# A change to a kernel

A Trainium2 kernel in raw Bass. Each change is traced through the code before it is run; then its result is given, and at the end why.

## The inputs

From the reference program:

~~~python
kernel_name = 'mk_perceiver_d1_seqx_r4_b5b664'
~~~

The reference program's inputs, by name, type and shape:

~~~text
x: float32 [64, 64, 256]
ctx_768: float32 [64, 256, 192]
L0_xattn_Wq: float32 [256, 512]
L0_xattn_Wk: float32 [192, 512]
L0_xattn_Wv: float32 [192, 512]
L0_xattn_Wo: float32 [512, 256]
L0_xattn_bo: float32 [256]
L0_attn_Wq: float32 [256, 256]
L0_attn_bq: float32 [256]
L0_attn_Wk: float32 [256, 256]
L0_attn_bk: float32 [256]
L0_attn_Wv: float32 [256, 256]
L0_attn_bv: float32 [256]
L0_attn_Wo: float32 [256, 256]
L0_attn_bo: float32 [256]
L0_attn_rw: float32 [16, 16, 64]
L0_ffn_router_w: float32 [256, 8]
L0_ffn_w_in: float32 [8, 256, 256]
L0_ffn_b_in: float32 [8, 256]
L0_ffn_w_out: float32 [8, 256, 256]
L0_ffn_b_out: float32 [8, 256]
~~~

## The kernel

This version passes the check below. Parts that the changes do not touch are left out, as marked.

~~~python
from contextlib import ExitStack
import concourse.bass as bass
from concourse import mybir
F32 = mybir.dt.float32
F32R = mybir.dt.float32r
U32 = mybir.dt.uint32
ALU = mybir.AluOpType
ACT = mybir.ActivationFunctionType
AX = mybir.AxisListType
P = 128
BANK = 512
LN_EPS = 1e-5
PHI_EPS = 1e-6
def after(engine, semaphore, value):
    if isinstance(value, int) and value <= 0:
        return
    engine.wait_ge(semaphore, value)
def settle(nc, semaphore, value, scratch):
    nc.vector.wait_ge(semaphore, value)
# ... lines 20 to 26 stand in the diff
    DH = 64
    SCALE = DH ** -0.5
    TB = P // NQ
    NT = NB // TB
    UT = 2
    NU = NT // UT
    UTOK = UT * P
    CB = TB * NC // P
    JT = NC // P
    HP = INNER // P
    KD = D // P
    DR = DC - P
    assert NQ == DH == DR == 64 and HP * P == BANK and CB * P == BANK
    x_tiles = x.rearrange("(t b) q d -> (b q) t d", b=TB)
    ctx_tiles = ctx_in.rearrange("(t b) (j p) d -> t p (b j) d", b=TB, p=P)
    with ExitStack() as stack:
        def sb(name, shape, dt=F32):
            return stack.enter_context(nc.sbuf_tensor(name, shape, dt))
        def sem(name):
            return stack.enter_context(nc.semaphore(name))
        raw = sb("xa_raw", [P, 8, BANK])
# ... lines 48 to 57 left out
        ones_rows = sb("ones_rows", [P, P], F32R)
# ... lines 59 to 70 left out
        minus_half = sb("xa_minus_half", [P, UT, 1])
# ... lines 72 to 83 left out
        score_ps = stack.enter_context(nc.psum_tensor("score_ps", [P, 4, BANK], F32))
        proj_ps = stack.enter_context(nc.psum_tensor("proj_ps", [P, 3, BANK], F32))
        turn_ps = stack.enter_context(nc.psum_tensor("turn_ps", [P, BANK], F32))
# ... lines 87 to 89 left out
        w_hi_done = sem("w_hi_done")
        w_lo_done = sem("w_lo_done")
        consts_done = sem("xa_consts_done")
        ident_zeroed = sem("ident_zeroed")
        ident_done = sem("ident_done")
        rows_zeroed = sem("xa_rows_zeroed")
# ... lines 96 to 107 left out
        rstd_done = sem("xa_rstd_done")
# ... lines 109 to 120 left out
        pt_full = sem("pt_full")
        pt_even_done = sem("pt_even_done")
        pt_odd_done = sem("pt_odd_done")
        o_full = sem("o_full")
        oT_hi_done = sem("oT_hi_done")
# ... lines 126 to 131 stand in the diff
        VALUE_BANK = [2, 0, 1, 2]
        WEIGHTS = 6
        block = stack.enter_context(nc.Block())
        @block.sync
        def _(sp):
            def load_ctx(t, buf):
                src = ctx_tiles[bass.ds(t, 1), :, :, :].rearrange("a p m d -> p (a m) d")
                sp.dma_start(ctx_nat[buf][:, :, 0:DC], src).then_inc(ctx_here[buf], 16)
                sp.dma_start(ctx_nat[buf][:, :, DC:2 * P], src[:, :, P:DC]).then_inc(ctx_here[buf], 16)
            def load_x(u):
                sp.dma_start(xres[:, bass.ds(UT * u, UT), :], x_tiles[:, bass.ds(UT * u, UT), :]).then_inc(x_here, 16)
            load_x(0)
            load_ctx(0, 0)
            sp.dma_start(raw[:, 0:2, :], Wq.rearrange("(k p) n -> p k n", p=P)).then_inc(w_in, 16)
            for r, w in ((2, Wk), (4, Wv)):
                sp.dma_start(raw[:, r, :], w[0:P, :]).then_inc(w_in, 16)
                for half in range(2):
                    sp.dma_start(raw[half * DR:(half + 1) * DR, r + 1, :], w[P:DC, :]).then_inc(w_in, 16)
            sp.dma_start(raw[:, 6:8, :].rearrange("p a (b n) -> p (a b) n", b=2),
                         Wo.rearrange("(k p) n -> p k n", p=P)).then_inc(w_in, 16)
            for row in (0, 32):
                sp.dma_start(bo_raw[row:row + 1, :], bo.rearrange("(a n) -> a n", a=1)).then_inc(w_in, 16)
# ... lines 154 to 159 stand in the diff
                    load_ctx(UT * u + a, a)
            with sp.Fori(1, NU - 1) as u:
                loads(u)
                sp.wait_ge(x_here, 16 * u + 16)
                load_x(u + 1)
            loads(NU - 1)
        @block.gpsimd
        def _(pool):
            nc.gpsimd.memset(ident[:, :], 0.0).then_inc(ident_zeroed, 1)
            pool.wait_ge(ident_zeroed, 1)
            nc.gpsimd.affine_select(out=ident[:, :], in_=ident[:, :], compare_op=ALU.not_equal, fill=1.0,
                                    base=0, pattern=[[-1, P]], channel_multiplier=1).then_inc(ident_done, 1)
            pool.wait_ge(ident_done, 1)
            def rstd_of(u):
                pool.wait_ge(var_done, u + 1)
                nc.gpsimd.tensor_tensor(rstd[:, :, :], var_eps[:, :, :], minus_half[:, :, :], ALU.pow
                                        ).then_inc(rstd_done, 1)
            def normalise(t):
                for b in range(TB):
                    pool.wait_ge(inv_done, TB * t + b + 1)
                    nc.gpsimd.tensor_tensor(probs[:, b, :, :], probs[:, b, :, :],
                                            inv_sum[:, b, :].unsqueeze(2).to_broadcast([P, HP, NC]), ALU.mult
                                            ).then_inc(probs_done, 1)
            pool.wait_ge(consts_done, CONSTS)
            rstd_of(0)
            with pool.Fori(0, NU - 1) as u:
                normalise(UT * u)
                rstd_of(u + 1)
                normalise(UT * u + 1)
            for a in range(UT):
                normalise(UT * (NU - 1) + a)
        W_IN = 16 * 10
        weights = [(wq_hi, wq_lo, 0), (wk_hi, wk_lo, 2), (wv_hi, wv_lo, 4)]
# ... lines 193 to 197 left out
        def _(act):
            def ctxT_of(t):
                act.wait_ge(ctx_turned, 2 * t + 1)
                nc.scalar.activation(ctxT_hi[:, :], proj_ps[:, CTX_BANK[0], :], ACT.Copy).then_inc(ctxT_hi_done, 1)
                act.wait_ge(ctx_turned, 2 * t + 2)
                nc.scalar.activation(ctxT_rest[:, :], proj_ps[:, CTX_BANK[1], :], ACT.Copy).then_inc(ctxT_hi_done, 1)
            def kT_of(t, hp):
                act.wait_ge(k_full, HP * t + hp + 1)
                nc.scalar.activation(kT_hi[:, hp, :], proj_ps[:, KEY_BANK[hp], :], ACT.Copy).then_inc(kT_hi_done, 1)
            def v_of(t, buf, m):
                act.wait_ge(v_full, CB * t + m + 1)
                nc.scalar.activation(v_nat[buf][:, m, :], proj_ps[:, VALUE_BANK[m], :], ACT.Copy).then_inc(v_even_done, 1)
# ... lines 210 to 213 left out
            def q_of(u, g):
                act.wait_ge(q_full, 2 * u + g + 1)
                src = turn_ps[:, :].rearrange("p (c i) -> p c i", i=NQ)
                for h in range(2):
                    rows = slice(h * DH, (h + 1) * DH)
                    dst = q_hi[rows, 2 * g:2 * g + 2, :, h * NQ:(h + 1) * NQ].rearrange("p a c i -> p (a c) i")
                    nc.scalar.activation(dst, src[rows], ACT.Copy, scale=SCALE).then_inc(q_hi_done, 1)
# ... lines 221 to 225 left out
            def probsT_of(t, g):
                act.wait_ge(pt_full, 4 * t + g + 1)
                nc.scalar.activation(probsT[:, g, :], turn_ps[:, :], ACT.Copy).then_inc(pt_even_done, 1)
            def oT_of(t):
                for b in range(TB):
                    act.wait_ge(o_full, TB * t + b + 1)
                    for h in range(2):
                        rows = slice(h * DH, (h + 1) * DH)
                        src = score_ps[rows, b, :].rearrange("p (a n) -> p a n", n=P)[:, :, h * NQ:(h + 1) * NQ]
                        nc.scalar.activation(oT_hi[rows, :, b * NQ:(b + 1) * NQ], src, ACT.Copy).then_inc(oT_hi_done, 1)
            act.wait_ge(w_in, W_IN)
            for hi, lo, src in weight_views():
                nc.scalar.activation(hi, src, ACT.Copy).then_inc(w_hi_done, 1)
            act.wait_ge(consts_done, CONSTS)
            act.wait_ge(rows_zeroed, 2)
            for row in (0, 32):
                nc.scalar.activation(bo_rows[row:row + 1, :], bo_raw[row:row + 1, :], ACT.Copy).then_inc(w_hi_done, 1)
# ... lines 243 to 252 left out
            def tile(u, a, last):
                t = UT * u + a
                nxt = (a + 1) % 2
                more = not (last and a == 1)
                if more:
                    ctxT_of(t + 1)
                for hp in range(HP):
                    exp_of(t, 0, hp)
                if not last and a == 1:
                    xnT_of(u + 1)
                if more:
                    kT_of(t + 1, 0)
                exp_of(t, 1, 0)
                if more:
                    kT_of(t + 1, 1)
                if not last and a == 1:
                    q_of(u + 1, 0)
                exp_of(t, 1, 1)
                if more:
                    kT_of(t + 1, 2)
                exp_of(t, 1, 2)
                exp_of(t, 1, 3)
                if more:
                    kT_of(t + 1, 3)
                if not last and a == 1:
                    q_of(u + 1, 1)
                if more:
                    v_of(t + 1, nxt, 0)
                probsT_of(t, 0)
                if more:
# ... lines 283 to 289 stand in the diff
            tile(NU - 1, 1, True)
        @block.vector
        def _(dve):
            def moments_of(u):
                for a in range(UT):
                    dve.wait_ge(x_here, 16 * u + 16)
                    nc.vector.bn_stats(stats[:, a, :], slot(xres, UT * u + a)).then_inc(stats_done, 1)
# ... lines 297 to 301 left out
            def xn_of(u):
                dve.wait_ge(rstd_done, u + 1)
                for a in range(UT):
                    nc.vector.tensor_scalar(xn[:, a:a + 1, :], slot(xres, UT * u + a), moments[:, a, 0:1], rstd[:, a, :],
                                            ALU.subtract, ALU.mult).then_inc(xn_done, 1)
            def ctxT_of(t):
                dve.wait_ge(ctxT_hi_done, 2 * t + 1)
                nc.vector.tensor_tensor(ctxT_lo[:, :], proj_ps[:, CTX_BANK[0], :], ctxT_hi[:, :].bitcast(F32), ALU.subtract
                                        ).then_inc(ctxT_done, 1)
                dve.wait_ge(ctxT_hi_done, 2 * t + 2)
                nc.vector.tensor_tensor(ctxT_rest[DR:P, :], proj_ps[DR:P, CTX_BANK[1], :], ctxT_rest[DR:P, :].bitcast(F32),
                                        ALU.subtract).then_inc(ctxT_done, 1)
            def kT_of(t, hp):
                dve.wait_ge(kT_hi_done, HP * t + hp + 1)
                nc.vector.tensor_tensor(kT_lo[:, hp, :], proj_ps[:, KEY_BANK[hp], :], kT_hi[:, hp, :].bitcast(F32),
                                        ALU.subtract).then_inc(kT_done, 1)
# ... lines 318 to 325 left out
            def q_of(u, g):
                src = turn_ps[:, :].rearrange("p (c i) -> p c i", i=NQ)
                for h in range(2):
                    rows = slice(h * DH, (h + 1) * DH)
                    part = [q[rows, 2 * g:2 * g + 2, :, h * NQ:(h + 1) * NQ].rearrange("p a c i -> p (a c) i")
                            for q in (q_hi, q_lo)]
                    dve.wait_ge(q_hi_done, 4 * u + 2 * g + h + 1)
                    nc.vector.scalar_tensor_tensor(out=part[1], in0=src[rows], scalar=SCALE, in1=part[0].bitcast(F32),
                                                   op0=ALU.mult, op1=ALU.subtract).then_inc(q_done, 1)
# ... lines 335 to 345 left out
            def oT_of(t):
                for b in range(TB):
                    for h in range(2):
                        rows = slice(h * DH, (h + 1) * DH)
                        cols = slice(b * NQ, (b + 1) * NQ)
                        src = score_ps[rows, b, :].rearrange("p (a n) -> p a n", n=P)[:, :, h * NQ:(h + 1) * NQ]
                        dve.wait_ge(oT_hi_done, 2 * TB * t + 2 * b + h + 1)
                        nc.vector.tensor_tensor(oT_lo[rows, :, cols], src, oT_hi[rows, :, cols].bitcast(F32),
                                                ALU.subtract).then_inc(oT_done, 1)
            def x_of(t):
                dve.wait_ge(out_full, t + 1)
                dst = slot(xres, t)
                nc.vector.tensor_tensor(dst, turn_ps[:, 0:D].unsqueeze(1), dst, ALU.add).then_inc(x_done, 1)
            nc.vector.memset(minus_half[:, :, :], -0.5).then_inc(consts_done, 1)
            for rows in (ones_rows, bo_rows):
                nc.vector.memset(rows[:, :].bitcast(F32), 0.0).then_inc(rows_zeroed, 1)
            for q in (q_hi, q_lo):
                nc.vector.memset(q[:, :, :, :].bitcast(F32), 0.0).then_inc(consts_done, 1)
            dve.wait_ge(rows_zeroed, 2)
            for row in (0, 32):
                nc.vector.memset(ones_rows[row:row + 1, :].bitcast(F32), 1.0).then_inc(consts_done, 1)
# ... lines 367 to 369 left out
            for n, (hi, lo, src) in enumerate(weight_views()):
                dve.wait_ge(w_hi_done, n + 1)
                nc.vector.tensor_tensor(lo, src, hi.bitcast(F32), ALU.subtract).then_inc(w_lo_done, 1)
            dve.wait_ge(w_hi_done, WEIGHTS)
            nc.vector.tensor_tensor(bo_rows[32:33, :], bo_raw[32:33, :], bo_rows[32:33, :].bitcast(F32), ALU.subtract
                                    ).then_inc(w_lo_done, 1)
# ... lines 376 to 385 left out
            def tile(u, a, last):
                t = UT * u + a
                nxt = (a + 1) % 2
                more = not (last and a == 1)
                if more:
                    ctxT_of(t + 1)
                max_of(t, 0)
                if not (isinstance(t, int) and t == 0):
                    x_of(t - 1)
                for n in range(1, 4):
                    max_of(t, n)
                if not last and a == 1:
                    xnT_of(u + 1)
                if more:
                    kT_of(t + 1, 0)
                inverse_of(t, 0)
                if more:
                    kT_of(t + 1, 1)
                if not last and a == 1:
                    q_of(u + 1, 0)
                if more:
                    kT_of(t + 1, 2)
                inverse_of(t, 1)
                if more:
                    kT_of(t + 1, 3)
                if not last and a == 1:
                    q_of(u + 1, 1)
                if more:
                    v_of(t + 1, nxt, 1)
                probsT_of(t, 1)
                if not last and a == 0:
                    moments_of(u + 1)
                if more:
                    v_of(t + 1, nxt, 3)
                probsT_of(t, 3)
                if not last and a == 0:
# ... lines 422 to 428 stand in the diff
            tile(NU - 1, 0, True)
            tile(NU - 1, 1, True)
            x_of(NT - 1)
        @block.tensor
        def _(pe):
            def products(out, pairs):
                for n, (w, m) in enumerate(pairs):
                    ins = nc.tensor.matmul(out, w, m, start=n == 0, stop=n == len(pairs) - 1)
                return ins
            def turn_ctx(u, buf):
                t = UT * u + buf
                pe.wait_ge(ctx_here[buf], 32 * u + 32)
                after(pe, v_odd_done, 2 * t)
                for m in range(CB):
                    ins = nc.tensor.transpose(proj_ps[:, CTX_BANK[0], m * P:(m + 1) * P], ctx_nat[buf][:, m, 0:P], ident[:, :])
                ins.then_inc(ctx_turned, 1)
                for m in range(CB):
                    ins = nc.tensor.transpose(proj_ps[:, CTX_BANK[1], m * P:(m + 1) * P], ctx_nat[buf][:, m, P:2 * P], ident[:, :])
                ins.then_inc(ctx_turned, 1)
            def context_pairs(hi, lo, moving_context, cols):
                pairs = [(ctxT_hi, hi[:, 0, :]), (ctxT_lo, hi[:, 0, :]), (ctxT_hi, lo[:, 0, :]),
# ... lines 450 to 475 left out
            def queries(u, g):
# ... lines 477 to 480 left out
                for i in range(2):
                    cols = slice((2 * g + i) * P, (2 * g + i + 1) * P)
# ... lines 483 to 532 left out
            pe.wait_ge(consts_done, CONSTS)
            turn_ctx(0, 0)
            turn_xn(0)
            pe.wait_ge(w_lo_done, WEIGHTS - 1)
# ... lines 537 to 544 left out
            def tile(u, a, last):
                t = UT * u + a
                more = not (last and a == 1)
                if more:
                    turn_ctx(u + (a + 1) // 2, (a + 1) % 2)
                scores(u, a, 0)
                if not (isinstance(t, int) and t == 0):
                    project_out(t - 1)
                for n in range(1, 4):
                    scores(u, a, n)
                if not last and a == 1:
                    turn_xn(u + 1)
                if more:
                    keys(t + 1, 0)
                    keys(t + 1, 1)
                if not last and a == 1:
                    queries(u + 1, 0)
                if more:
                    keys(t + 1, 2)
                    keys(t + 1, 3)
                if not last and a == 1:
                    queries(u + 1, 1)
                for g in range(4):
                    if more:
                        values(t + 1, g)
                    if g == 0 and not last and a == 1:
                        pe.wait_ge(q_done, 4 * u + 8)
                    turn_probs(t, g)
                mix_values(t, a)
            tile(0, 0, False)
            tile(0, 1, False)
            with pe.Fori(1, NU - 1) as u:
                tile(u, 0, False)
                tile(u, 1, False)
# ... lines 579 to 587 stand in the diff
    UTOK = UT * P
    TB = 2
    ROWS = P // TB
    KD = D // P
    HP = H // 2
    GP = HP // KD
    DV = DK + 1
    PAIR = TB * 2 * DV
    assert GP * P == BANK and 2 * F == P and KD * UTOK == BANK
    with ExitStack() as stack:
        def sb(name, shape, dt=F32):
# ... lines 599 to 612 stand in the diff
        moments = sb("moments", [P, UT, 2])
        var_eps = sb("var_eps", [P, UT, 1])
        rstd = sb("rstd", [P, UT, 1])
        minus_half = sb("minus_half", [P, UT, 1])
        xn = sb("xn", [P, UT, D])
        xnT_hi = sb("xnT_hi", [P, KD, UTOK], F32R)
        xnT_lo = sb("xnT_lo", [P, KD, UTOK], F32R)
        qk_hi = [sb(f"{n}_hi", [P, KD, UTOK], F32R) for n in "qk"]
        qk_lo = [sb(f"{n}_lo", [P, KD, UTOK], F32R) for n in "qk"]
        v_ones = sb("v_ones", [P, UT, HP, TB, 2, DV])
        k_feat = sb("k_feat", [P, UT, KD, BANK])
        q_feat = sb("q_feat", [P, HP, UTOK])
        kv = sb("kv", [P, UT, HP, TB, 2, DV])
        den = sb("den", [P, UT, H])
        inv_den = sb("inv_den", [P, UT, H])
        o_nat = sb("o_nat", [P, UT, D])
        oT_hi = sb("oT_hi", [P, UT, KD, P], F32R)
        oT_lo = sb("oT_lo", [P, UT, KD, P], F32R)
        turn_ps = stack.enter_context(nc.psum_tensor("la_turn_ps", [P, BANK], F32))
        q_ps = stack.enter_context(nc.psum_tensor("la_q_ps", [P, BANK], F32))
        k_ps = stack.enter_context(nc.psum_tensor("la_k_ps", [P, BANK], F32))
# ... lines 634 to 645 stand in the diff
        rstd_done = sem("rstd_done")
        xn_done = sem("xn_done")
        xn_turned = sem("xn_turned")
        xnT_hi_done = sem("xnT_hi_done")
        xnT_done = sem("xnT_done")
# ... lines 651 to 660 left out
        den_done = sem("den_done")
        inv_done = sem("inv_done")
        o_done = sem("o_done")
        o_turned = sem("o_turned")
        oT_hi_done = sem("oT_hi_done")
# ... lines 666 to 698 stand in the diff
                act.wait_ge(xn_turned, u + 1)
                nc.scalar.activation(xnT_hi[:, :, :].rearrange("p k n -> p (k n)"), turn_ps[:, :], ACT.Copy
                                     ).then_inc(xnT_hi_done, 1)
            def qk_of(u, i):
                act.wait_ge(qk_full[i], u + 1)
                for k in range(KD):
                    src = (q_ps, k_ps)[i][:, k * UTOK:(k + 1) * UTOK]
                    nc.scalar.activation(qk_hi[i][:, k, :], src, ACT.Identity, bias=bias_cols[:, i, k:k + 1]
                                         ).then_inc(qk_hi_done[i], 1)
            def v_of(u):
                act.wait_ge(v_full, u + 1)
                for a in range(UT):
                    for b in range(TB):
                        rows = slice(b * ROWS, (b + 1) * ROWS)
                        src = ends_ps[rows, a * D:(a + 1) * D].rearrange("p (c h d) -> p c h d", h=2, d=DK)
                        nc.scalar.activation(v_ones[rows, a, :, b, :, 0:DK], src, ACT.Copy).then_inc(v_done, 1)
            def kv_of(t, a):
                act.wait_ge(kv_full, t + 1)
                for h in range(2):
                    rows = slice(h * F, (h + 1) * F)
                    src = sum_ps[rows, :, 0:GP * PAIR].rearrange("p g (c n) -> p g c n", n=2 * DV)[:, :, :, h * DV:(h + 1) * DV]
                    dst = kv[rows, a, :, :, h, :].rearrange("p (g c) b d -> p g (c b) d", g=2)
                    nc.scalar.activation(dst, src, ACT.Copy).then_inc(kv_done, 1)
            def oT_of(t, a):
# ... lines 723 to 740 stand in the diff
                    oT_of(UT * u - 1, 1)
                kv_of(UT * u, 0)
                if not last:
                    xnT_of(u + 1)
                kv_of(UT * u + 1, 1)
# ... lines 746 to 752 left out
            with act.Fori(1, NU - 1) as u:
                unit(u, False, False)
            unit(NU - 1, False, True)
            oT_of(UT * NU - 1, 1)
        @block.vector
        def _(dve):
            def moments_of(u):
                for a in range(UT):
                    nc.vector.bn_stats(stats[:, a, :], slot(xres, UT * u + a)).then_inc(stats_done, 1)
# ... lines 762 to 766 left out
            def xn_of(u):
                dve.wait_ge(rstd_done, u + 1)
                for a in range(UT):
                    nc.vector.tensor_scalar(xn[:, a:a + 1, :], slot(xres, UT * u + a), moments[:, a, 0:1], rstd[:, a, :],
                                            ALU.subtract, ALU.mult).then_inc(xn_done, 1)
# ... lines 772 to 776 left out
            def qk_of(u, i):
                dve.wait_ge(qk_hi_done[i], KD * u + KD)
                for k in range(KD):
                    nc.vector.scalar_tensor_tensor(out=qk_lo[i][:, k, :], in0=(q_ps, k_ps)[i][:, k * UTOK:(k + 1) * UTOK],
                                                   scalar=bias_cols[:, i, k:k + 1], in1=qk_hi[i][:, k, :].bitcast(F32),
                                                   op0=ALU.add, op1=ALU.subtract).then_inc(qk_done[i], 1)
            def feat_of(u, n, dst):
                dve.wait_ge(feat_full, FEATS * u + n + 1)
                nc.vector.tensor_scalar(dst, feat_ps[:, n % 2, :], 0.0, PHI_EPS, ALU.max, ALU.add).then_inc(feat_done, 1)
# ... lines 786 to 790 left out
            def divide(t, a):
                dve.wait_ge(num_full, t + 1)
                for b in range(TB):
                    rows = slice(b * ROWS, (b + 1) * ROWS)
                    src = sum_ps[rows, :, 0:GP * PAIR].rearrange("p g (c b h d) -> p g c b h d", b=TB, h=2, d=DV)
                    nc.vector.tensor_scalar(den[rows, a, :].rearrange("p (g c h) -> p g c h", g=2, h=2),
                                            src[:, :, :, b, :, DK], PHI_EPS, None, ALU.add).then_inc(den_done, 1)
# ... lines 798 to 800 left out
                for b in range(TB):
                    rows = slice(b * ROWS, (b + 1) * ROWS)
                    for g in range(2):
                        src = sum_ps[rows, g, 0:GP * PAIR].rearrange("p (c b h d) -> p c b h d", b=TB, h=2, d=DV)
                        inv = inv_den[rows, a, g * 2 * GP:(g + 1) * 2 * GP].rearrange("p (c h) -> p c h", h=2)
                        dst = o_nat[rows, a, g * P:(g + 1) * P].rearrange("p (c h d) -> p c h d", h=2, d=DK)
                        nc.vector.tensor_tensor(dst, src[:, :, b, :, 0:DK], inv.unsqueeze(3).to_broadcast([ROWS, GP, 2, DK]),
                                                ALU.mult).then_inc(o_done, 1)
            def oT_of(t, a):
                dve.wait_ge(oT_hi_done, t + 1)
                nc.vector.tensor_tensor(oT_lo[:, a, :, :].rearrange("p k n -> p (k n)"), (turn_ps, q_ps)[a][:, 0:D],
                                        oT_hi[:, a, :, :].rearrange("p k n -> p (k n)").bitcast(F32), ALU.subtract
                                        ).then_inc(oT_done, 1)
            def x_of(u):
                dve.wait_ge(out_full, u + 1)
# ... lines 816 to 843 stand in the diff
            def unit(u, first, last):
                k_feat_of(u, 0)
                if not first:
                    oT_of(UT * u - 1, 1)
                k_feat_of(u, 1)
# ... lines 849 to 873 left out
        def _(pe):
# ... lines 875 to 888 left out
            def project_qk(u, i):
# ... lines 890 to 893 left out
                for m in range(KD):
                    cols = slice(m * P, (m + 1) * P)
# ... lines 896 to 909 left out
            def k_features(u, a):
                pe.wait_ge(qk_done[1], KD * u + KD)
                tok = slice(a * P, (a + 1) * P)
                for k in range(KD):
                    n = KD * a + k
                    after(pe, feat_done, FEATS * u + max(n - 1, 0))
                    products(feat_ps[:, n % 2, :], three(qk_hi[1][:, k, tok], qk_lo[1][:, k, tok],
                                                         rw_hi[:, k, :], rw_lo[:, k, :])).then_inc(feat_full, 1)
            def q_features(u, c):
# ... lines 919 to 922 left out
                for i in range(2):
                    k, pair = (2 * c + i) // GP, (2 * c + i) % GP
                    cols = slice(pair * P, (pair + 1) * P)
# ... lines 926 to 941 left out
            def numerators(u, a):
# ... lines 943 to 949 left out
                for c in range(HP):
                    out = sum_ps[:, c // GP, (c % GP) * PAIR:(c % GP + 1) * PAIR]
                    ins = nc.tensor.matmul(out, q_feat[:, c, tok],
                                           kv[:, a, c, :, :, :].rearrange("p b h d -> p (b h d)"), start=True, stop=True)
                ins.then_inc(num_full, 1)
            def turn_o(u, a, q_done_next=None):
# ... lines 956 to 959 left out
                for k in range(KD):
                    ins = nc.tensor.transpose((turn_ps, q_ps)[a][:, k * P:(k + 1) * P], o_nat[:, a, k * P:(k + 1) * P], ident[:, :])
                ins.then_inc(o_turned, 1)
            def project_out(u, a, last_v):
# ... lines 964 to 966 left out
                    pe.wait_ge(v_done, last_v)
                w_hi, w_lo = split["wo"]
                ins = products(ends_ps[:, a * D:(a + 1) * D],
                         [(ones_rows[:, :], bias_rows[:, 1, :])] +
                         [pair for k in range(KD) for pair in
# ... lines 972 to 982 stand in the diff
                k_features(u, 0)
                if not first:
                    project_out(u - 1, 0, V_DONE)
                    turn_o(u - 1, 1, KD * u + KD)
                k_features(u, 1)
# ... lines 988 to 1012 left out
def mixture(nc, router_w, w_in, b_in, w_out, b_out, xres, ident, out):
    E, D, H = w_in.shape
    TOP = 2
    NT = xres.shape[1]
    UT = 4
    NU = NT // UT
    UTOK = UT * P
    KD = D // P
    KH = H // P
    LANE = 32
# ... lines 1023 to 1025 left out
    with ExitStack() as stack:
        def sb(name, shape, dt=F32):
            return stack.enter_context(nc.sbuf_tensor("moe_" + name, shape, dt))
        def sem(name):
            return stack.enter_context(nc.semaphore("moe_" + name))
# ... lines 1031 to 1048 left out
        minus_half = sb("minus_half", [P, UT, 1])
# ... lines 1050 to 1073 left out
        w_here = sem("w_here")
        zeroed = sem("zeroed")
        ids_done = sem("ids_done")
        consts_done = sem("consts_done")
        w_hi_done = sem("w_hi_done")
        w_lo_done = sem("w_lo_done")
# ... lines 1080 to 1082 left out
        rstd_done = sem("rstd_done")
# ... lines 1084 to 1100 left out
        W_HERE = 16 * (2 * E + KD + E + 3)
        CONSTS = 1
        ROUTE = 5 + 2 * UT + 7
        block = stack.enter_context(nc.Block())
        @block.sync
        def _(sp):
            for e in range(E):
                sp.dma_start(raw_in[:, e, :, :], w_in[e].rearrange("(k p) n -> p k n", p=P)).then_inc(w_here, 16)
                sp.dma_start(raw_out[:, e, :, :], w_out[e].rearrange("(k p) n -> p k n", p=P)).then_inc(w_here, 16)
                sp.dma_start(b_in_cols[:, e, :], b_in[e].rearrange("(k p) -> p k", p=P),
                             allow_slow_non_contiguous=True).then_inc(w_here, 16)
            for k in range(KD):
                sp.dma_start(raw_router[:, k, :], router_w[k * P:(k + 1) * P, :]).then_inc(w_here, 16)
            sp.wait_ge(zeroed, 3)
            for n in range(3):
                sp.dma_start(b_out_raw[n * LANE:n * LANE + E, :], b_out).then_inc(w_here, 16)
            with sp.Fori(0, NU) as u:
                sp.wait_ge(y_done, 2 * USES * u + 2 * USES)
                sp.dma_start(out_tiles[:, bass.ds(UT * u, UT), :], xres[:, bass.ds(UT * u, UT), :]).then_inc(stored, 16)
            sp.wait_ge(stored, 16 * NU)
        @block.gpsimd
        def _(pool):
            nc.gpsimd.iota(expert_ids[:, :, :], pattern=[[0, UT], [1, E]], base=0, channel_multiplier=0,
                           allow_small_or_imprecise_dtypes=True).then_inc(ids_done, 1)
            pool.wait_ge(ids_done, 1)
            pool.wait_ge(consts_done, CONSTS)
            with pool.Fori(0, NU) as u:
                pool.wait_ge(var_done, u + 1)
                nc.gpsimd.tensor_tensor(rstd[:, :, :], var_eps[:, :, :], minus_half[:, :, :], ALU.pow
                                        ).then_inc(rstd_done, 1)
        pieces = [(router_hi[:, :, :], router_lo[:, :, :], raw_router[:, :, :])]
# ... lines 1132 to 1134 left out
        WEIGHTS = len(pieces) + 1
        @block.scalar
        def _(act):
            def xnT_of(u):
                for k in range(KD):
                    act.wait_ge(xn_turned, KD * u + k + 1)
                    nc.scalar.activation(xnT_hi[:, k, :], aux_ps[:, k, :], ACT.Copy).then_inc(xnT_hi_done, 1)
            def exps_of(u):
                act.wait_ge(shifted_done, u + 1)
                nc.scalar.activation(exps[:, :, :], shifted[:, :, :], ACT.Exp).then_inc(exps_done, 1)
            def gatesT_of(u):
                act.wait_ge(gates_turned, u + 1)
                nc.scalar.activation(gatesT[:, :], aux_ps[:, 1, :], ACT.Copy).then_inc(gatesT_done, 1)
            def hidden_of(u, e):
                i = e % 2
                for m in range(KH):
                    act.wait_ge(h_full, KH * (E * u + e) + m + 1)
                    nc.scalar.activation(h[i][:, m, :], h_ps[:, 2 * i + m, :], ACT.Gelu_apprx_tanh,
                                         bias=b_in_cols[:, e, m:m + 1]).then_inc(gelu_done, 1)
                for m in range(KH):
                    act.wait_ge(gelu_done, KH * (E * u + e) + m + 1)
                    nc.scalar.activation(h_hi[i][:, m, :], h[i][:, m, :], ACT.Copy).then_inc(h_hi_done, 1)
            act.wait_ge(w_here, W_HERE)
            for hi, lo, src in pieces:
                nc.scalar.activation(hi, src, ACT.Copy).then_inc(w_hi_done, 1)
            act.wait_ge(zeroed, 3)
            nc.scalar.activation(b_out_rows[:, :], b_out_raw[:, :], ACT.Copy).then_inc(w_hi_done, 1)
            xnT_of(0)
            exps_of(0)
            def unit(u, last):
                hidden_of(u, 0)
                hidden_of(u, 1)
                gatesT_of(u)
                for e in range(2, E):
                    hidden_of(u, e)
                if not last:
                    xnT_of(u + 1)
                    exps_of(u + 1)
            with act.Fori(0, NU - 1) as u:
                unit(u, False)
            unit(NU - 1, True)
        @block.vector
        def _(dve):
# ... lines 1178 to 1242 left out
            def add_expert(u, use, e):
                for j in range(2):
                    dve.wait_ge(y_full, 2 * (USES * u + use) + j + 1)
                    after(dve, y_done, 2 * USES * u + max(2 * use + j - 1, 0))
                    for i in range(2):
                        a = 2 * j + i
                        dst = slot(xres, UT * u + a)
# ... lines 1250 to 1253 left out
            def add_biases(u, use):
                for j in range(2):
                    dve.wait_ge(y_full, 2 * (USES * u + use) + j + 1)
                    dve.wait_ge(y_done, 2 * USES * u + max(2 * use + j - 1, 0))
                    dst = xres[:, bass.ds(UT * u + 2 * j, 2), :]
# ... lines 1259 to 1271 left out
            rows = slice(2 * LANE, 3 * LANE)
            nc.vector.tensor_tensor(b_out_rows[rows, :], b_out_raw[rows, :], b_out_rows[rows, :].bitcast(F32), ALU.subtract
                                    ).then_inc(w_lo_done, 1)
# ... lines 1275 to 1302 left out
        def _(pe):
# ... lines 1304 to 1330 left out
            def hidden(u, e):
# ... lines 1332 to 1334 left out
                for m in range(KH):
                    after(pe, gelu_done, KH * E * u + max(KH * (e - 2) + m + 1, 0))
                    cols = slice(m * P, (m + 1) * P)
# ... lines 1338 to 1363 left out
            pe.wait_ge(w_lo_done, WEIGHTS)
# ... lines 1365 to 1383 left out
            with pe.Fori(1, NU - 1) as u:
                unit(u, False)
            unit(NU - 1, True)
def perceiver_block(nc, x, ctx, xattn, attn, ffn, out):
    NT = x.shape[0] * x.shape[1] // P
# ... lines 1389 to 1396 stand in the diff
         "L0_attn_rw"]
_FFN = ["L0_ffn_router_w", "L0_ffn_w_in", "L0_ffn_b_in", "L0_ffn_w_out", "L0_ffn_b_out"]
def kernel(**inputs):
    import numpy as _np
    import concourse.bacc as _bacc
# ... lines 1402 to 1404 left out
    for name in ["x", "ctx_768"] + _XATTN + _ATTN + _FFN:
        a = _np.ascontiguousarray(inputs[name])
        arrays[f"in_{name}"] = a
        aps[name] = nc.dram_tensor(f"in_{name}", a.shape, mybir.dt.from_np(a.dtype), kind="ExternalInput").ap()
    out = nc.dram_tensor("out", inputs["x"].shape, F32, kind="ExternalOutput").ap()
# ... lines 1410 to 1412 left out
~~~

## The check

Each version is built for the chip and then run in the instruction-level simulator with its race detector on. The run must end, and the outputs must be finite and agree with the reference within bounds. A version can fail by a data race, a semaphore race, a deadlock, NaN or inf, wrong values, a read of memory that it has not written, or a refusal by the build. The simulator fills memory that was never written with NaN and refuses most reads of bytes that still belong to an earlier tile. The race detector takes semaphore waits and drains, with what follows from them, as order. Queue order serves between TensorE's matmuls and transposes, except in the row-tile case below; on another engine it does not order a compute instruction's write after an earlier compute instruction's read, whatever the distance. It also counts as data races, when nothing orders them, two engines on one PSUM bank and 32-partition quadrant, reads included; two matmuls from different row tiles of one tiling mode into one bank and quadrant; and two Pool instructions in which different Q7 cores both read or both write the same 16 partitions, the cores being counted from each operand's start partition. A wait on an engine's compute instruction covers its earlier compute instructions. Most reads of SBUF or PSUM bytes last written under another tensor's name are refused, padding included.

## Change 1, to the kernel above

~~~diff
--- before.py
+++ after.py
@@ -20,7 +20,61 @@
     nc.vector.memset(scratch, 0.0)
 def slot(tiles, t):
     return tiles[:, bass.ds(t, 1), :]
-def cross_attention(nc, x, ctx_in, Wq, Wk, Wv, Wo, bo, xres, ident):
+def linear_attention_weights(nc, stack, D, H, F):
+    KD = D // P
+    w = {}
+    for name, cols in (("wq", D), ("wk", D), ("wv", D), ("wo", D), ("rw", H // KD * F)):
+        for part in ("hi", "lo"):
+            w[f"{name}_{part}"] = stack.enter_context(nc.sbuf_tensor(f"la_{name}_{part}", [P, KD, cols], F32R))
+    w["bias_cols"] = stack.enter_context(nc.sbuf_tensor("la_bias_cols", [P, 2, KD], F32))
+    w["bias_raw"] = stack.enter_context(nc.sbuf_tensor("la_bias_raw", [P, 2, D], F32))
+    w["bias_rows"] = stack.enter_context(nc.sbuf_tensor("la_bias_rows", [P, 2, D], F32R))
+    for name in ("rw_zeroed", "rows_zeroed", "here", "hi_done", "lo_done"):
+        w[name] = stack.enter_context(nc.semaphore("la_w_" + name))
+    return w
+LA_PIECES = ("wq", "wk", "wv", "wo", "rw")
+def la_raw(raw, n, w):
+    start = sum(w[name + "_hi"].shape[1] * w[name + "_hi"].shape[2] for name in LA_PIECES[:n])
+    _, kd, cols = w[LA_PIECES[n] + "_hi"].shape
+    return raw[:, start:start + kd * cols].rearrange("p (k n) -> p k n", k=kd)
+def load_linear_attention(sp, raw, w, Wq, bq, Wk, bk, Wv, bv, Wo, bo, rw):
+    H, DK, F = rw.shape
+    KD = Wq.shape[0] // P
+    for n, src in enumerate((Wq, Wk, Wv, Wo)):
+        sp.dma_start(la_raw(raw, n, w), src.rearrange("(k p) n -> p k n", p=P)).then_inc(w["here"], 16)
+    for i, b in enumerate((bq, bk)):
+        sp.dma_start(w["bias_cols"][:, i, :], b.rearrange("(k p) -> p k", p=P), allow_slow_non_contiguous=True
+                     ).then_inc(w["here"], 16)
+    for i, b in enumerate((bv, bo)):
+        for row in (0, 32):
+            sp.dma_start(w["bias_raw"][row:row + 1, i, :], b.rearrange("(a n) -> a n", a=1)).then_inc(w["here"], 16)
+    sp.wait_ge(w["rw_zeroed"], 1)
+    for h in range(H):
+        k, i = h // (H // KD), h % (H // KD)
+        sp.dma_start(la_raw(raw, 4, w)[i * DK:(i + 1) * DK, k, i * F:(i + 1) * F], rw[h, :, :]).then_inc(w["here"], 16)
+def zero_linear_attention(nc, raw, w):
+    nc.vector.memset(la_raw(raw, 4, w), 0.0).then_inc(w["rw_zeroed"], 1)
+    nc.vector.memset(w["bias_rows"][:, :, :].bitcast(F32), 0.0).then_inc(w["rows_zeroed"], 1)
+def split_linear_attention_hi(nc, act, raw, w, here):
+    act.wait_ge(w["here"], here)
+    act.wait_ge(w["rw_zeroed"], 1)
+    for n, name in enumerate(LA_PIECES):
+        nc.scalar.activation(w[name + "_hi"][:, :, :], la_raw(raw, n, w), ACT.Copy
+                             ).then_inc(w["hi_done"], 1)
+    act.wait_ge(w["rows_zeroed"], 1)
+    for row in (0, 32):
+        nc.scalar.activation(w["bias_rows"][row:row + 1, :, :], w["bias_raw"][row:row + 1, :, :], ACT.Copy
+                             ).then_inc(w["hi_done"], 1)
+def split_linear_attention_lo(nc, dve, raw, w, here):
+    dve.wait_ge(w["here"], here)
+    for n, name in enumerate(LA_PIECES):
+        dve.wait_ge(w["hi_done"], n + 1)
+        nc.vector.tensor_tensor(w[name + "_lo"][:, :, :], la_raw(raw, n, w), w[name + "_hi"][:, :, :].bitcast(F32), ALU.subtract
+                                ).then_inc(w["lo_done"], 1)
+    dve.wait_ge(w["hi_done"], len(LA_PIECES) + 2)
+    nc.vector.tensor_tensor(w["bias_rows"][32:33, :, :], w["bias_raw"][32:33, :, :], w["bias_rows"][32:33, :, :].bitcast(F32),
+                            ALU.subtract).then_inc(w["lo_done"], 1)
+def cross_attention(nc, x, ctx_in, Wq, Wk, Wv, Wo, bo, xres, ident, next_weights, next_inputs):
     NB, NQ, D = x.shape
     _, NC, DC = ctx_in.shape
     INNER = Wq.shape[1]
@@ -126,6 +180,8 @@
         oT_done = sem("oT_done")
         out_full = sem("xa_out_full")
         x_done = sem("xa_x_done")
+        NEXT_HERE = 16 * (4 + 2 + 4 + next_inputs[-1].shape[0])
+        raw_flat = raw[:, :, :].rearrange("p a n -> p (a n)")
         CONSTS = 5
         CTX_BANK = [2, 0]
         KEY_BANK = [1, 2, 0, 1]
@@ -154,6 +210,9 @@
             load_ctx(1, 1)
             sp.wait_ge(x_here, 16)
             load_x(1)
+            sp.wait_ge(w_hi_done, WEIGHTS)
+            sp.wait_ge(w_lo_done, WEIGHTS - 1)
+            load_linear_attention(sp, raw_flat, next_weights, *next_inputs)
             def loads(u):
                 for a in range(2):
                     sp.wait_ge(ctxT_done, 4 * u + 2 * a - 2)
@@ -283,7 +342,10 @@
                     v_of(t + 1, nxt, 2)
                 probsT_of(t, 2)
                 oT_of(t)
-            with act.Fori(0, NU - 1) as u:
+            tile(0, 0, False)
+            tile(0, 1, False)
+            split_linear_attention_hi(nc, act, raw_flat, next_weights, NEXT_HERE)
+            with act.Fori(1, NU - 1) as u:
                 tile(u, 0, False)
                 tile(u, 1, False)
             tile(NU - 1, 0, True)
@@ -422,7 +484,9 @@
                     xn_of(u + 1)
                 oT_of(t)
             tile(0, 0, False)
+            zero_linear_attention(nc, raw_flat, next_weights)
             tile(0, 1, False)
+            split_linear_attention_lo(nc, dve, raw_flat, next_weights, NEXT_HERE)
             with dve.Fori(1, NU - 1) as u:
                 tile(u, 0, False)
                 tile(u, 1, False)
@@ -579,9 +643,7 @@
             tile(NU - 1, 0, True)
             tile(NU - 1, 1, True)
             project_out(NT - 1)
-def linear_attention(nc, Wq, bq, Wk, bk, Wv, bv, Wo, bo, rw, xres, ident):
-    D = Wq.shape[0]
-    H, DK, F = rw.shape
+def linear_attention(nc, weights, D, H, DK, F, xres, ident):
     NT = xres.shape[1]
     UT = 2
     NU = NT // UT
@@ -599,14 +661,9 @@
             return stack.enter_context(nc.sbuf_tensor("la_" + name, shape, dt))
         def sem(name):
             return stack.enter_context(nc.semaphore("la_" + name))
-        raw = [sb(f"raw{i}", [P, KD, D]) for i in range(4)]
-        raw_rw = sb("raw_rw", [P, KD, BANK])
-        split = {n: (sb(n + "_hi", [P, KD, D], F32R), sb(n + "_lo", [P, KD, D], F32R)) for n in ("wq", "wk", "wv", "wo")}
-        rw_hi = sb("rw_hi", [P, KD, BANK], F32R)
-        rw_lo = sb("rw_lo", [P, KD, BANK], F32R)
-        bias_cols = sb("bias_cols", [P, 2, KD])
-        bias_raw = sb("bias_raw", [P, 2, D])
-        bias_rows = sb("bias_rows", [P, 2, D], F32R)
+        split = {n: (weights[n + "_hi"], weights[n + "_lo"]) for n in ("wq", "wk", "wv", "wo")}
+        rw_hi, rw_lo = weights["rw_hi"], weights["rw_lo"]
+        bias_cols, bias_rows = weights["bias_cols"], weights["bias_rows"]
         ones_rows = sb("ones_rows", [P, P], F32R)
         scratch = sb("scratch", [P, 1])
         stats = sb("stats", [P, UT, 6])
@@ -634,12 +691,8 @@
         feat_ps = stack.enter_context(nc.psum_tensor("la_feat_ps", [P, 2, BANK], F32))
         sum_ps = stack.enter_context(nc.psum_tensor("la_sum_ps", [P, 2, BANK], F32))
         ends_ps = stack.enter_context(nc.psum_tensor("la_ends_ps", [P, BANK], F32))
-        w_here = sem("w_here")
-        rw_zeroed = sem("rw_zeroed")
-        rows_zeroed = sem("rows_zeroed")
         consts_done = sem("consts_done")
-        w_hi_done = sem("w_hi_done")
-        w_lo_done = sem("w_lo_done")
+        exponent_done = sem("exponent_done")
         stats_done = sem("stats_done")
         moments_done = sem("moments_done")
         var_done = sem("var_done")
@@ -666,33 +719,29 @@
         oT_done = sem("oT_done")
         out_full = sem("out_full")
         x_done = sem("x_done")
-        W_HERE = 16 * (4 + 2 + 4 + H)
-        CONSTS = 1 + 2 + 1 + 2 * TB
+        CONSTS = 3 + 2 + UT * TB
         FEATS = 2 * UT + HP // 2
         block = stack.enter_context(nc.Block())
-        @block.sync
-        def _(sp):
-            for r, w in zip(raw, (Wq, Wk, Wv, Wo)):
-                sp.dma_start(r[:, :, :], w.rearrange("(k p) n -> p k n", p=P)).then_inc(w_here, 16)
-            for i, b in enumerate((bq, bk)):
-                sp.dma_start(bias_cols[:, i, :], b.rearrange("(k p) -> p k", p=P), allow_slow_non_contiguous=True).then_inc(w_here, 16)
-            for i, b in enumerate((bv, bo)):
-                for row in (0, 32):
-                    sp.dma_start(bias_raw[row:row + 1, i, :], b.rearrange("(a n) -> a n", a=1)).then_inc(w_here, 16)
-            sp.wait_ge(rw_zeroed, 1)
-            for h in range(H):
-                k, i = h // (2 * GP), h % (2 * GP)
-                sp.dma_start(raw_rw[i * DK:(i + 1) * DK, k, i * F:(i + 1) * F], rw[h, :, :]).then_inc(w_here, 16)
         @block.gpsimd
         def _(pool):
-            pool.wait_ge(consts_done, CONSTS)
-            with pool.Fori(0, NU) as u:
+            def rstd_of(u):
                 pool.wait_ge(var_done, u + 1)
                 nc.gpsimd.tensor_tensor(rstd[:, :, :], var_eps[:, :, :], minus_half[:, :, :], ALU.pow
                                         ).then_inc(rstd_done, 1)
-        pieces = [(split[n][0][:, :, :], split[n][1][:, :, :], r[:, :, :]) for n, r in zip(("wq", "wk", "wv", "wo"), raw)]
-        pieces.append((rw_hi[:, :, :], rw_lo[:, :, :], raw_rw[:, :, :]))
-        WEIGHTS = len(pieces) + 2
+            pool.wait_ge(exponent_done, 1)
+            rstd_of(0)
+            pool.wait_ge(rstd_done, 1)
+            fills = [(ones_rows[:, :].bitcast(F32), 0.0),
+                     (v_ones[:, :, :, :, :, :].rearrange("p a c b h d -> p (a c b h d)"), 0.0),
+                     (kv[:, :, :, :, :, :].rearrange("p a c b h d -> p (a c b h d)"), 0.0)]
+            fills += [(ones_rows[row:row + 1, :].bitcast(F32), 1.0) for row in (0, 32)]
+            fills += [(v_ones[b * ROWS:(b + 1) * ROWS, a, :, b, :, DK:DV], 1.0) for a in range(UT) for b in range(TB)]
+            for n, (dst, value) in enumerate(fills):
+                after(pool, consts_done, n)
+                nc.gpsimd.memset(dst, value).then_inc(consts_done, 1)
+            pool.wait_ge(consts_done, CONSTS)
+            with pool.Fori(1, NU) as u:
+                rstd_of(u)
         @block.scalar
         def _(act):
             def xnT_of(u):
@@ -723,18 +772,10 @@
                 act.wait_ge(o_turned, t + 1)
                 nc.scalar.activation(oT_hi[:, a, :, :].rearrange("p k n -> p (k n)"), (turn_ps, q_ps)[a][:, 0:D],
                                      ACT.Copy).then_inc(oT_hi_done, 1)
-            act.wait_ge(w_here, W_HERE)
-            act.wait_ge(rw_zeroed, 1)
-            for hi, lo, src in pieces:
-                nc.scalar.activation(hi, src, ACT.Copy).then_inc(w_hi_done, 1)
-            act.wait_ge(rows_zeroed, 2)
-            for row in (0, 32):
-                nc.scalar.activation(bias_rows[row:row + 1, :, :], bias_raw[row:row + 1, :, :], ACT.Copy
-                                     ).then_inc(w_hi_done, 1)
-            act.wait_ge(consts_done, CONSTS)
             xnT_of(0)
             qk_of(0, 0)
             qk_of(0, 1)
+            act.wait_ge(consts_done, CONSTS)
             v_of(0)
             def unit(u, first, last):
                 if not first:
@@ -816,28 +857,9 @@
                 dst = xres[:, bass.ds(UT * u, UT), :]
                 nc.vector.tensor_tensor(dst, ends_ps[:, :].rearrange("p (a n) -> p a n", a=UT), dst, ALU.add
                                         ).then_inc(x_done, 1)
-            nc.vector.memset(minus_half[:, :, :], -0.5).then_inc(consts_done, 1)
-            nc.vector.memset(raw_rw[:, :, :], 0.0).then_inc(rw_zeroed, 1)
-            nc.vector.memset(ones_rows[:, :].bitcast(F32), 0.0).then_inc(rows_zeroed, 1)
-            nc.vector.memset(bias_rows[:, :, :].bitcast(F32), 0.0).then_inc(rows_zeroed, 1)
-            nc.vector.memset(v_ones[:, :, :, :, :, :].rearrange("p a c b h d -> p (a c b h d)"), 0.0).then_inc(rows_zeroed, 1)
-            nc.vector.memset(kv[:, :, :, :, :, :].rearrange("p a c b h d -> p (a c b h d)"), 0.0).then_inc(consts_done, 1)
-            dve.wait_ge(rows_zeroed, 3)
-            for row in (0, 32):
-                nc.vector.memset(ones_rows[row:row + 1, :].bitcast(F32), 1.0).then_inc(consts_done, 1)
-            for a in range(UT):
-                for b in range(TB):
-                    rows = slice(b * ROWS, (b + 1) * ROWS)
-                    nc.vector.memset(v_ones[rows, a, :, b, :, DK:DV], 1.0).then_inc(consts_done, 1)
+            nc.vector.memset(minus_half[:, :, :], -0.5).then_inc(exponent_done, 1)
             moments_of(0)
             xn_of(0)
-            dve.wait_ge(w_here, W_HERE)
-            for n, (hi, lo, src) in enumerate(pieces):
-                dve.wait_ge(w_hi_done, n + 1)
-                nc.vector.tensor_tensor(lo, src, hi.bitcast(F32), ALU.subtract).then_inc(w_lo_done, 1)
-            dve.wait_ge(w_hi_done, WEIGHTS)
-            nc.vector.tensor_tensor(bias_rows[32:33, :, :], bias_raw[32:33, :, :], bias_rows[32:33, :, :].bitcast(F32),
-                                    ALU.subtract).then_inc(w_lo_done, 1)
             xnT_of(0)
             qk_of(0, 0)
             qk_of(0, 1)
@@ -972,11 +994,11 @@
                           three(oT_hi[:, a, k, :], oT_lo[:, a, k, :], w_hi[:, k, :], w_lo[:, k, :])])
                 if a == UT - 1:
                     ins.then_inc(out_full, 1)
-            pe.wait_ge(consts_done, CONSTS)
             turn_xn(0)
-            pe.wait_ge(w_lo_done, WEIGHTS - 1)
+            pe.wait_ge(weights["lo_done"], len(LA_PIECES) + 1)
             project_qk(0, 0)
             project_qk(0, 1)
+            pe.wait_ge(consts_done, CONSTS)
             project_v(0)
             def unit(u, first, last):
                 V_DONE = UT * TB * (u + 1)
@@ -1389,8 +1411,10 @@
     with ExitStack() as stack:
         xres = stack.enter_context(nc.sbuf_tensor("xres", [P, NT, x.shape[2]], F32))
         ident = stack.enter_context(nc.sbuf_tensor("ident", [P, P], F32))
-        cross_attention(nc, x, ctx, *xattn, xres, ident)
-        linear_attention(nc, *attn, xres, ident)
+        H, DK, F = attn[-1].shape
+        weights = linear_attention_weights(nc, stack, x.shape[2], H, F)
+        cross_attention(nc, x, ctx, *xattn, xres, ident, weights, attn)
+        linear_attention(nc, weights, x.shape[2], H, DK, F, xres, ident)
         mixture(nc, *ffn, xres, ident, out)
 _XATTN = ["L0_xattn_Wq", "L0_xattn_Wk", "L0_xattn_Wv", "L0_xattn_Wo", "L0_xattn_bo"]
 _ATTN = ["L0_attn_Wq", "L0_attn_bq", "L0_attn_Wk", "L0_attn_bk", "L0_attn_Wv", "L0_attn_bv", "L0_attn_Wo", "L0_attn_bo",
~~~

### Trace

1. Hunks, in order.
- New helpers: `linear_attention_weights` (ten weight tensors, three bias tensors, five semaphores), `la_raw`, load, zero, hi split and lo split; `cross_attention` gains two parameters.
- `NEXT_HERE` and `raw_flat`, a view of `xa_raw`.
- SP: two waits, then the early load, before `loads`.
- ACT: iterations of u = 0 unrolled, the hi split, loop from 1.
- DVE: zeroing between tile(0,0) and tile(0,1), lo split after it.
- `linear_attention`: new signature; raw, split and bias tensors and their semaphores go; `exponent_done` added; `CONSTS` changed; sync block removed; Pool does the fills; the consts waits on ACT and PE move; DVE loses memsets and splits; PE waits on `weights["lo_done"]`.
- `perceiver_block` creates the weights in its outer stack.

2. Do the shapes fit `xa_raw`? `KD * UTOK == BANK` with UTOK = 256 gives KD = 2, D = 256. `2 * F == P` gives F = 64, and `GP * P == BANK` gives GP = 4, HP = 8, H = 16. Each of wq, wk, wv, wo takes 2·256 = 512 columns; rw has H // KD * F = 512 columns, times 2 = 1024. Starts are 0, 512, 1024, 1536, 2048, end 3072 of 8·512 = 4096. So the first four lie in raw rows 0 to 3, and rw in rows 4 and 5 (old Wv). In bounds. DK = 16, so the block i = 7 ends at partition 128 and column 512.

3. Argument order: `_ATTN` runs Wq, bq, Wk, bk, Wv, bv, Wo, bo, rw as far as the printed names show, and `load_linear_attention` takes the same order; `next_inputs[-1]` is rw, shape[0] = 16. DMAs: 4 + 2 + 4 + 16 = 26, and `NEXT_HERE` = 16·26 = 416. Every wait on `here` asks for the whole total, so partial increments cannot satisfy it.

4. May the DMAs overwrite raw rows 0 to 3 while an old split reads them? SP waits `w_hi_done` at 6 and `w_lo_done` at 5. The old pieces are wq, wk, wv and wo, plus two bias rows on ACT: 6; DVE does four plus one: 5. All raw readers are therefore finished. The old DMA writes are covered too, since ACT waited `w_in` at 160, ten DMAs, before the splits.

5. May the DVE memset of rows 4 and 5 collide with the old reads? ACT's reads: DVE waited `w_hi_done` for each piece. DVE's own read of Wv for `wv_lo` comes earlier on the same queue, and queue order does not serve for a write after a read. A semaphore path is needed. PE does `pe.wait_ge(w_lo_done, WEIGHTS - 1)` before any tile; in tile(0,0) it issues `keys(t + 1, 0)`; ACT's `kT_of` waits `k_full`, and DVE's `kT_of(1, 0)` waits `kT_hi_done` at 5. That chain returns to DVE before `zero_linear_attention`. Ordered.

6. rw contents: SP waits `rw_zeroed` at 1 before the sixteen block loads. ACT waits `here` at 416 and `rw_zeroed`; DVE waits `here` again. The off-diagonal zeros come from the memset under the same tensor name, so no NaN is read. For biases, `bias_raw` is loaded and read at rows 0 and 32 only. `bias_rows` is zeroed by DVE, ACT waits `rows_zeroed` before its two rows, and DVE waits `hi_done` at 7 = 5 + 2 before row 32. Both inputs of that subtraction start at partition 32, one quadrant.

7. Can the new waits form a cycle? SP stops at `rw_zeroed` with ctx 0, ctx 1, x 0 and x 1 already issued. DVE tile(0,0) needs `ctxT_of(1)` and `moments_of(1)`: x_here 32, ctx tile 1. Neither depends on a later SP transfer, so the memset happens. SP then runs the rw loads and `loads(1)`, whose first wait is ctxT_done 2. DVE and ACT tile(0,1) need ctx tile 2, which `loads(1)` gives without waiting for a split.

8. ACT's split follows its tile(0,1) and needs only `here`, `rw_zeroed` and `rows_zeroed`, all released before or during tile(0,1). DVE's lo split follows its own tile(0,1) and waits on ACT's split. Would ACT's tile(0,1) need something DVE gives only afterwards? Its last act, `oT_of(1)`, needs PE's `mix_values(1)`, fed by DVE's tile(0,1). PE's project_out(1) and DVE's x_of(1) belong to the next tile. The bodies of `mix_values` and `exp_of` are left out; the printed calls show no cycle.

9. ACT unrolling: tile(0,0), tile(0,1), then Fori(1, NU - 1): the same tiles as Fori(0, NU - 1), in the same order. Integer wait values such as 2t + 1 are positive where printed. A middle trip and the final two tiles are as before.

10. `linear_attention`, Pool: `exponent_done` at 1 covers `minus_half`; `rstd_of(0)` waits var_done 1. Fills: 3 + 2 + 4 = 9, and `CONSTS` = 3 + 2 + 2·2 = 9. Fill n waits consts_done ≥ n, so each memset starts only after all previous ones are complete. This matters because the Trainium skill's GPSIMD page says consecutive Pool instructions are no barrier between cores. Memsets are SBUF only, hence legal there. Units 1 to NU − 1 then run in the loop, so each unit gets one `pow`.

11. Readers of the fills. ACT runs xnT_of and qk_of first, which use xnT, PSUM and `bias_cols`, then waits CONSTS before `v_of(0)` and so before any `kv_of`. PE waits CONSTS before `project_v(0)`, the first user of `ones_rows` suggested by the code; `project_qk` is partly left out, but its bias is added in `qk_of` through `bias_cols`, not through a ones row. DVE's printed code touches none of the filled tensors. Could a delayed fill of `v_ones` overwrite ACT's values? ACT waits for all nine, so no.

12. Weights across blocks: `lo_done` totals 5 + 1 = 6, and PE waits `len(LA_PIECES) + 1` = 6. The last lo step waited hi 7, so row 0 and all hi parts follow. `bias_cols` in the second block is read by ACT and DVE, both of which waited `here` at 416 in the first. The removed `w_here`, `rw_zeroed` and `rows_zeroed` have no printed waits left. New tensor names match the removed `la_` ones, with no duplicate; semaphore names carry `la_w_`.

13. Space: the outer stack now holds 8·2 KiB + 2·4 KiB + about 4 KiB = 28 KiB per partition through all three blocks, including `mixture`. The total there cannot be formed, since many tensors are unseen. It is the remaining doubt.

14. Weighing. No fault was found in counts, order or legality. The riskiest new access is the DVE memset over the old Wv in `xa_raw`; it is closed by `pe.wait_ge(w_lo_done, WEIGHTS - 1)` carried back through `dve.wait_ge(kT_hi_done, HP * t + hp + 1)`. A refusal for space would come next. The forecast is a pass.

Verdict before the run: it passes the check (chance of passing: 84 in 100).

### Result

The version passed the check.

## Why change 1 passed

A near version failed with a data race:

~~~text
RaceCondition: Serialization hazard (Pool instruction with Q7 core 0 writing SBUF partitions 64-79 then Pool instruction with Q7 core 4 writing SBUF partitions 64-79): the earlier instruction is Pool instruction #96 and engine Pool is only synchronized with Pool instructions through #95 when the current instruction issues; two Q7 cores both reading, or both writing, the same 16 SBUF partitions at the same time can corrupt data and hang the Pool engine (seen on trn2 hardware). Make the Pool engine wait for the earlier instruction's completion before it issues the current one.
Earlier instruction:
[cut]
~~~

From that version to this one:

~~~diff
--- before.py
+++ after.py
@@ -725,4 +725,11 @@
         @block.gpsimd
         def _(pool):
+            def rstd_of(u):
+                pool.wait_ge(var_done, u + 1)
+                nc.gpsimd.tensor_tensor(rstd[:, :, :], var_eps[:, :, :], minus_half[:, :, :], ALU.pow
+                                        ).then_inc(rstd_done, 1)
+            pool.wait_ge(exponent_done, 1)
+            rstd_of(0)
+            pool.wait_ge(rstd_done, 1)
             fills = [(ones_rows[:, :].bitcast(F32), 0.0),
                      (v_ones[:, :, :, :, :, :].rearrange("p a c b h d -> p (a c b h d)"), 0.0),
@@ -733,9 +740,7 @@
                 after(pool, consts_done, n)
                 nc.gpsimd.memset(dst, value).then_inc(consts_done, 1)
-            pool.wait_ge(exponent_done, 1)
-            with pool.Fori(0, NU) as u:
-                pool.wait_ge(var_done, u + 1)
-                nc.gpsimd.tensor_tensor(rstd[:, :, :], var_eps[:, :, :], minus_half[:, :, :], ALU.pow
-                                        ).then_inc(rstd_done, 1)
+            pool.wait_ge(consts_done, CONSTS)
+            with pool.Fori(1, NU) as u:
+                rstd_of(u)
         @block.scalar
         def _(act):
~~~

The easiest place to break is Pool's passage from its fills back to `rstd_of`. The last entry of `fills` has a = 1, b = 1 and writes `v_ones` from partition 64. Counted from that start, Q7 core 0 writes partitions 64-79. The following `ALU.pow` writes `rstd` from partition 0, so core 4 writes 64-79.

The rule comes from the message: two cores must not both write the same 16 partitions unless Pool waits for the earlier instruction. The GPSIMD page agrees that consecutive Pool instructions are no barrier.

In this version `pool.wait_ge(consts_done, CONSTS)` stands after the fills. `CONSTS` is 9 and there are nine fills, so the ninth has completed before the loop's first `pow`.

In the near version only `exponent_done` and `var_done` were waited for there, and no Pool instruction raises either. `after(pool, consts_done, n)` with n = 8 covered the fills up to the eighth. That fits "only synchronized with Pool instructions through #95" and makes #96 the ninth fill. The message's second instruction is likely the first `pow`, as its listing is cut.

This version also moves `rstd_of(0)` before the fills and adds `pool.wait_ge(rstd_done, 1)`.

On a chip. No chip run of this version is shown, and a pass in the simulator leaves that open.

The trace in hindsight. The forecast was right. Step 10 came nearest: it counted nine fills against `CONSTS` = 9 and cited the missing barrier between cores. It closed only fill after fill. It never quoted `pool.wait_ge(consts_done, CONSTS)` between the ninth fill and the loop's `pow`, nor counted cores from start partition 64, so the real risk was covered in part. Step 14 named the memset over old Wv as riskiest instead.

Step 8 leaned on left-out bodies, and step 11 on a partly unseen `project_qk`. The pass settles the space doubt of step 13 and step 8's doubt about a cycle, for the simulated run.

To carry over. When memsets that start at different partitions move to Pool, map the cores from each start partition and check that a completion wait or an explicit drain separates each from any later Pool instruction in which a different core writes the same 16 partitions, including the last memset from the work after the loop.
